# A change to a kernel

A Trainium2 kernel in raw Bass. Each change is traced through the code before it is run; then its result is given, and at the end why.

## The kernel

This version passes the check below. Parts that the changes do not touch are left out, as marked.

~~~python
from contextlib import ExitStack
import concourse.bass as bass
from concourse import mybir
F32 = mybir.dt.float32
BF16 = mybir.dt.bfloat16
I32 = mybir.dt.int32
U32 = mybir.dt.uint32
ALU = mybir.AluOpType
ACT = mybir.ActivationFunctionType
AX = mybir.AxisListType.X
P = 128
D = 256
KC = D // P
NTOK = 64 * 64
NT = NTOK // P
GT = 4
GS = GT * P
NG = NTOK // GS
HEADS = 16
HD = D // HEADS
# ... lines 21 to 30 left out
CHOICES = 8
TD = 16
YB = 8
# ... lines 34 to 45 stand in the diff
class Layer:
    def __init__(self, name, experts, top, hidden, chunks, bias):
        self.name, self.E, self.K, self.H, self.NC, self.bias = name, experts, top, hidden, chunks, bias
        self.MH = hidden // chunks
        self.tiles = -(-(NTOK * top // P + experts - 1) // TD) * TD
# ... lines 51 to 53 left out
L0 = Layer("a", 16, 6, 176, 2, True)
L1 = Layer("b", 64, 8, 96, 1, False)
MT = max(L0.tiles, L1.tiles)
def flamingo(nc, x, ctxT, gates, wqkvT, bqkv, woT, bo, gate0T, gate0b, exp0, exp0b, sh1T, sh3T, sh2T, shb, bs2,
             wkv_w, wkv_u, gate1T, exp1, out):
    qkv_d = nc.dram_tensor("qkv_d", (NG, 3, D, GS), F32).ap()
    o_d = nc.dram_tensor("o_d", (NG, D, GS), F32).ap()
# ... lines 61 to 67 stand in the diff
        def sb_in(stack):
            def sb(name, shape, dt=F32):
                names[name] = names.get(name, 0) + 1
                return stack.enter_context(nc.sbuf_tensor(f"{name}_{names[name]}", shape, dt))
            return sb
        def sem(name):
            return ctx.enter_context(nc.semaphore(name))
        sb = sb_in(ctx)
# ... lines 76 to 79 left out
        ident = sb("ident", [P, P])
        ones = sb("ones", [P, P])
        ones_h = sb("ones_h", [P, P], BF16)
        before = sb("before", [P, P], BF16)
        tgate = sb("tgate", [P, 4])
        stats = sb("stats", [P, NT, 6])
        mean = sb("mean", [P, NT])
# ... lines 87 to 96 stand in the diff
        h_y = sb("h_y", [P, YB, D])
        e_xT = h_y[:].rearrange("p (s c a) d -> p s c (a d)", s=2, c=KC)
# ... lines 99 to 125 left out
        def routing(s_, E):
            r = dict(
# ... lines 128 to 130 left out
                idx=s_("r_idx", [P, GT, CHOICES], U32), sl=s_("r_sl", [P, GT, CHOICES]), ie=s_("r_ie", [P, E]),
                cnt=[s_(f"r_cnt{i}", [P, E]) for i in range(2)], K=[s_(f"r_K{i}", [P, E]) for i in range(2)],
# ... lines 133 to 138 stand in the diff
        with ExitStack() as st:
            s_ = sb_in(st)
            s_("h_x", [P, NB, HB, RW])
            r_l = {"a": routing(s_, L0.E)}
# ... lines 143 to 150 stand in the diff
            e_w2 = s_("e_w2", [P, 3, D])
            e_b = s_("e_b", [P, 6])
            e_bs2 = s_("e_bs2", [P, D])
# ... lines 154 to 159 stand in the diff
            s_ = sb_in(st)
            s_("h_x", [P, NB, HB, RW])
            r_l["b"] = routing(s_, L1.E)
            e_g1 = s_("e_g1", [P, KC, L1.E])
            g1_end = nc.sbuf_base
# ... lines 165 to 174 stand in the diff
            h_hT = s_("h_hT", [P, 2, L0.NC, P])
            with ExitStack() as st1:
# ... lines 177 to 192 stand in the diff
            s_ = sb_in(st)
            s_("h_x", [P, NB, HB, RW])
# ... lines 195 to 214 left out
            k_a = s_("k_a", [P, GT, L0.K * D])
            assert nc.sbuf_base <= nc.sbuf_top - big, (nc.sbuf_base, nc.sbuf_top - big)
        with ExitStack() as st:
            s_ = sb_in(st)
            s_("h_x", [P, NB, HB, RW])
# ... lines 220 to 229 stand in the diff
        const_ready = sem("const_ready")
# ... lines 231 to 257 left out
        op_done = sem("op_done")
        d_in = sem("d_in")
        bo_in = sem("bo_in")
        gate_in = sem("gate_in")
# ... lines 262 to 268 stand in the diff
        g_tr = sem("g_tr")
# ... lines 270 to 283 left out
        lay = {}
        for L in (L0, L1):
# ... lines 286 to 292 stand in the diff
                u_done=sem(f"u_done{n}"),
# ... lines 294 to 296 left out
                ht_done=sem(f"ht_done{n}"),
# ... lines 298 to 309 stand in the diff
        wk_less = sem("wk_less")
# ... lines 311 to 313 left out
        t_in = [sem(f"t_in{s}") for s in range(2)]
        t_done = sem("t_done")
# ... lines 316 to 325 left out
        k_in = sem("k_in")
# ... lines 327 to 329 left out
        out_st = sem("out_st")
# ... lines 331 to 339 left out
        def tiles_of_groups(L, n):
            return NTOK // NG * L.K // P * n + L.E - 1
        SUM_PARTS = {"a": 6, "b": 5}
        sum_at = {"a": {}, "b": {}}
# ... lines 344 to 346 left out
        for t in range(NT - GT):
# ... lines 348 to 354 stand in the diff
            for part in range(SUM_PARTS["a"]):
                while room.get(j, 0) >= (2 if j % 4 == 3 or late else 1):
# ... lines 357 to 359 left out
        halves = [h_x[:, NB - 1].rearrange("p j c -> p (j c)")[:, 0:CHOICES // 2 * D], s_b[:]]
# ... lines 361 to 367 left out
        def voids_landed(eng, g):
            eng.wait_ge(void0_st[g % 2], 16 * sum(voids_of(i + 1) - voids_of(i) for i in range(2 + g % 2, g + 1, 2)))
# ... lines 370 to 387 stand in the diff
                sp.dma_start(dst, src).then_inc(in_sem, 16)
# ... lines 389 to 397 left out
            def x_load(q):
                part = slice(q * NT // 4, (q + 1) * NT // 4)
                sp.dma_start(x_res[:, part, :], x_v[:, part, :]).then_inc(x_in[q], 16)
# ... lines 401 to 412 left out
            def k_load(g, s):
                for t in range(TB):
                    rows = slice(HD * t, HD * t + HD)
                    sp.dma_start(k_diag[s][rows, t], qk_v[bass.ds(g, 1), 0, t].rearrange("a d h n -> (a d) h n"))\
                      .then_inc(kq_in[s], 16)
            def q_load(g, s):
                for t in range(TB):
                    rows = slice(HD * t, HD * t + HD)
                    sp.dma_start(q_pad[s][rows, HEADS:2 * HEADS],
                                 qk_v[bass.ds(g, 1), 2, t].rearrange("a d h n -> (a d) h n")).then_inc(kq_in[s], 16)
# ... lines 423 to 425 left out
            def v_load(g):
                for t in range(TB):
                    sp.dma_start(v_diag[HEADS * t:HEADS * t + HEADS, t],
                                 v_v[bass.ds(g, 1), 1, t].rearrange("a g d n -> (a g) d n")).then_inc(v_in, 16)
# ... lines 430 to 455 left out
            def attended(g):
                sp.wait_ge(o_st[g % 2], 16 * (g // 2 + 2))
                sp.dma_start(d_o[:, g % 2], od_v[g]).then_inc(o_in[g % 2], 16)
            sp.wait_ge(sc_done, NG)
            attended(0)
            sp.dma_start(d_w[:], woT.rearrange("(c p) n -> p c n", p=P)).then_inc(d_in, 16)
# ... lines 462 to 471 left out
            for g in (2, 3):
                sp.wait_ge(op_done, g - 1)
# ... lines 474 to 478 left out
            for g in range(4, NG):
                sp.wait_ge(op_done, g - 1)
                attended(g)
                e = 4 * (g - 4)
# ... lines 483 to 492 stand in the diff
                    e1 = min(e0 + WB, end)
# ... lines 494 to 534 stand in the diff
                        token_in(t)
# ... lines 536 to 542 stand in the diff
                sp.dma_start(w_v[:, g % 2], ctx_v[g]).then_inc(wk_v[g % 2], 16)
            def residual_out(g):
                sp.wait_ge(wk_yu, g + 1)
                cols = slice(g * GT * D, (g + 1) * GT * D)
                sp.dma_start(x_d[:, cols], x_res[:].rearrange("p t d -> p (t d)")[:, cols]).then_inc(x_st, 16)
            sp.dma_start(w_wu[:, 0:KC], wkv_w).then_inc(wk_in, 16)
            sp.dma_start(w_wu[:, KC:2 * KC], wkv_u).then_inc(wk_in, 16)
# ... lines 550 to 557 stand in the diff
                if g + 2 < NG:
# ... lines 559 to 563 left out
            weights1(weight_parts[1])
# ... lines 565 to 581 stand in the diff
            sp.wait_ge(out_st, 16 * NT)
            end_stage(sp, "I1")
# ... lines 584 to 586 left out
        def _(pool):
            pool.memset(ones[:], 1.0)
# ... lines 589 to 595 stand in the diff
            pool.affine_select(out=before[:], in_=ones_h[:], pattern=[[1, P]], compare_op=ALU.is_gt, fill=0.0,
                               base=0, channel_multiplier=-1)
            def count(ap, pattern, base=0, step=0):
# ... lines 599 to 611 stand in the diff
            pool.dma_start(void_d.rearrange("(n p) c -> p n c", p=P), voids).then_inc(void_in, 16)
# ... lines 613 to 631 left out
            def numbers(L):
                count(r_l[L.name]["ie"][:], [[1, L.E]])
# ... lines 634 to 639 stand in the diff
                        voids_landed(pool, g)
# ... lines 641 to 669 stand in the diff
            for L in (L0, L1):
                for name in ("t_done", "u_done", "ht_done", "d_done"):
                    pe.sem_inc(lay[L.name][name], 2)
# ... lines 673 to 698 left out
            pe.wait_ge(in_sem, 16 * n_load["A"])
# ... lines 700 to 795 left out
            def experts_of_tiles(L, nth):
                pe.wait_ge(tiles_done, nth)
# ... lines 798 to 850 left out
            end_stage(pe, "G0")
            def experts(L, w_all):
# ... lines 853 to 864 stand in the diff
# ... lines 865 to 875 left out
                def down(i, s, e):
                    pe.wait_ge(q["ht_ready"], i + 3)
                    pe.wait_ge(q["y_done"], i + YB - 1)
# ... lines 879 to 885 left out
                def body(b, first):
                    known = list(last)
                    for s in range(TD):
                        j = TD * b + s
                        tr(j, s, b)
                        if not (first and s < 1):
                            up(j - 1, (s - 1) % TD, known[s + 3])
                        if s % 4 == 0:
                            known += four_experts(pe, L, TD // 4 * b + s // 4)
                        if not (first and s < 2):
                            turn(j - 2, (s - 2) % TD)
                        if not (first and s < 3):
                            down(j - 3, (s - 3) % TD, known[s + 1])
                    last[:] = known[TD:]
# ... lines 900 to 911 left out
# ... lines 912 to 918 stand in the diff
                        m = pe.matmul(ps[:, h, :], ident[:], k_a[:, 2 * h:2 * h + 2, k * D:(k + 1) * D],
                                      start=(k == 0), stop=(k == L0.K - 1))
# ... lines 921 to 969 left out
        def _(act):
            act.sem_inc(ot_ready, 1)
            for s in range(2):
                act.sem_inc(o_st[s], 16)
            for L in (L0, L1):
                act.sem_inc(lay[L.name]["t_ready"], 2)
                act.sem_inc(lay[L.name]["ht_ready"], 2)
# ... lines 977 to 1004 left out
            act.wait_ge(in_sem, 16 * n_load["A"])
# ... lines 1006 to 1095 left out
            def experts(L):
                q = lay[L.name]
                h1 = L.H // L.NC
                def tr(i, s):
                    act.wait_ge(q["t_done"], i + 3)
# ... lines 1101 to 1103 left out
                def gate(i, s):
# ... lines 1105 to 1111 left out
                def turn(i, s):
                    act.wait_ge(q["ht_done"], i + 3)
# ... lines 1114 to 1137 stand in the diff
                        tr(j, s)
                        if L is L0 and j >= 4:
                            result(j - 4)
                        if not (first and s < 1):
# ... lines 1142 to 1149 stand in the diff
                n = L.tiles
                gate(n - 1, (n - 1) % TD)
# ... lines 1152 to 1163 left out
            def scaled(g, dst):
                for j in range(GT):
                    t = g * GT + j
                    m = act.activation(dst[:, j, 0:D], x_res[:, t, :], ACT.Identity, bias=mean[:, t:t + 1],
                                       scale=rstd[:, t:t + 1])
# ... lines 1169 to 1174 left out
            def rows_normalised(g):
                act.wait_ge(g_scale, g + 1)
                scaled(g, h_x[:, g % NB]).then_inc(g_norm, 1)
# ... lines 1178 to 1218 left out
        def _(dve):
# ... lines 1220 to 1327 left out
            def normalised_rows(L, g):
                q = lay[L.name]
# ... lines 1330 to 1336 stand in the diff
                for j in range(GT):
# ... lines 1338 to 1349 left out
            def chosen_experts(L, g):
                r, shape, K = r_l[L.name], [P, GT, L.E], L.K
# ... lines 1352 to 1399 left out
            def slots_of(L, g):
# ... lines 1401 to 1404 left out
                cnt0, cnt = r["cnt"][g % 2], r["cnt"][1 - g % 2]
                K0, K = r["K"][g % 2], r["K"][1 - g % 2]
                end0, end = r["end"][g % 2], r["end"][1 - g % 2]
# ... lines 1408 to 1421 left out
                dve.tensor_scalar(r["on"][:], r["new"][:], 0.0, None, ALU.is_gt)
# ... lines 1423 to 1432 left out
                dve.tensor_tensor(r["on"][:], r["on"][:], r["d"][:], ALU.mult)
                dve.drain()
                dve.tensor_tensor(r["s"][:], r["s"][:], r["ge"][:], ALU.add)
                dve.tensor_tensor(r["off"][:], r["off"][:], r["on"][:], ALU.add)
                dve.drain()
                dve.tensor_tensor(r["s"][:], r["s"][:], r["m"][:], ALU.mult)
                dve.scalar_tensor_tensor(r["base"][:], cnt[:], 1.0, r["off"][:], ALU.add, ALU.add)
                dve.drain()
                for j in range(GT):
# ... lines 1442 to 1449 stand in the diff
                dve.tensor_scalar(acc, tile_no[:, 0:n], r["endc"][:, 0:1], None, ALU.is_ge)
# ... lines 1451 to 1455 left out
                dve.wait_ge(tiles_sum, nth)
# ... lines 1457 to 1471 left out
                dve.drain()
# ... lines 1473 to 1481 stand in the diff
                dve.wait_ge(op_done, g + 1)
# ... lines 1483 to 1522 left out
            for g in range(NG):
# ... lines 1524 to 1532 left out
                if g + 2 < NG:
# ... lines 1534 to 1564 stand in the diff
                        dve.tensor_tensor(h_gu[:, s % 2, :], ps[:, 2 + s % 2, 0:2 * L.H],
                                          w_bias[:, bass.ds(e * 2 * L.H, 2 * L.H)], ALU.add).then_inc(q["b_done"], 1)
# ... lines 1567 to 1571 left out
# ... lines 1572 to 1584 stand in the diff
                    for (t, part), j in place_a.items():
# ... lines 1586 to 1590 left out
                def first_add_token(t, part):
# ... lines 1592 to 1598 stand in the diff
                        dve.tensor_tensor(c[:, 0:D], c[:, 0:D], c[:, (part - 1) * D:part * D], ALU.add)
                    elif part == 4:
                        dve.drain()
                        dve.scalar_tensor_tensor(x_res[:, t, :], c[:, 0:D], tgate[:, 2:3], x_res[:, t, :],
                                                 ALU.mult, ALU.add).then_inc(t_done, 1)
                    else:
# ... lines 1605 to 1626 stand in the diff
                    known = last + [None] * TD
                    for s in range(TD):
                        j = TD * b + s
                        if not (first and s < 1):
                            hidden(j - 1, (s - 1) % TD, known[s + 3])
# ... lines 1632 to 1639 stand in the diff
                            pick(j)
                        elif s % HB == 2:
                            place_of(s // HB, j // HB)
                        if L is L1:
# ... lines 1644 to 1667 stand in the diff
            experts(L0)
# ... lines 1669 to 1684 left out
            def row_scales(g):
# ... lines 1686 to 1692 stand in the diff
                return ap.rearrange("p b t -> p (b t)")
# ... lines 1694 to 1732 left out
            def residual(g):
                dve.wait_ge(wk_yt, g + 1)
                dve.scalar_tensor_tensor(group_of(g, x_res), ps[:, 0:2, :].rearrange("p a n -> p (a n)"),
                                         tgate[:, 1:2], group_of(g, x_res), ALU.mult, ALU.add).then_inc(wk_yu, 1)
# ... lines 1737 to 1754 left out
            for g in range(NG + 1):
# ... lines 1756 to 1779 left out
                if g:
# ... lines 1781 to 1792 stand in the diff
# ... lines 1793 to 1798 left out
def kernel(**inputs):
# ... lines 1800 to 1836 left out
    for name, v in feeds.items():
        v = np.ascontiguousarray(v)
        arrays[f"in_{name}"] = v
        args.append(nc.dram_tensor(f"in_{name}", v.shape, mybir.dt.from_np(v.dtype), kind="ExternalInput").ap())
    args.append(nc.dram_tensor("out_x", (NTOK, D), F32, kind="ExternalOutput").ap())
# ... lines 1842 to 1844 left out
~~~

## The check

Each version is built for the chip and then run in the instruction-level simulator with its race detector on. The run must end, and the outputs must be finite and agree with the reference within bounds. A version can fail by a data race, a semaphore race, a deadlock, NaN or inf, wrong values, a read of memory that it has not written, or a refusal by the build. The simulator fills memory that was never written with NaN and refuses most reads of bytes that still belong to an earlier tile.

## Change 1, to the kernel above

~~~diff
--- before.py
+++ after.py
@@ -34,12 +34,12 @@
 HB = 4
 NB = TD // HB
 WB = 8
-CH1 = CHOICES + 1
-META = CHOICES + 2 * CH1
-RW = D + META
+YP = 2
+YS = YB // YP
+RW = D + 2 * CHOICES
 RS = NB
-SUM_ROOM = 8
-NB_OF = {"a": NB, "b": NB - 1}
+SUM_ROOM = {"a": 8, "b": 14}
+FAR = 4096
 ROUND = 12582912.0
 VT = YB
 VE = VT
@@ -61,7 +61,7 @@
     x_d = nc.dram_tensor("x_d", (P, NT * D), F32).ap()
     xs_d = {L.name: nc.dram_tensor(f"xs_{L.name}", (L.tiles * P, RW), F32).ap() for L in (L0, L1)}
     void_d = nc.dram_tensor("void_d", (VE * P, RW), F32).ap()
-    y_d = {L.name: nc.dram_tensor(f"y_{L.name}", (NTOK * CHOICES + VE * P, D), F32).ap() for L in (L0, L1)}
+    y_d = {L.name: nc.dram_tensor(f"y_{L.name}", (L.tiles * P, D), F32).ap() for L in (L0, L1)}
     ctx = ExitStack()
     with ctx:
         names = {}
@@ -87,10 +87,10 @@
         rstd = sb("rstd", [P, NT])
         mean_v = sb("mean_v", [P, NT])
         tmp_t = sb("tmp_t", [P, NT])
-        slot_of = sb("slot_of", [P, NT, CHOICES], I32)
+        slot_of = {L.name: sb(f"slot_of_{L.name}", [P, NT, CHOICES], I32) for L in (L0, L1)}
         tile_no = sb("tile_no", [P, MT])
-        lane = sb("lane", [P, 1])
-        tail = sb("tail", [P, NT, CH1 + 1])
+        batch_end = sb("batch_end", [1, MT // HB])
+        need_w = sb("need_w", [1, MT // HB], I32)
         tile_w = sb("tile_w", [1, MT // 4], I32)
         place = {L.name: sb(f"place_{L.name}", [1, 4]) for L in (L0, L1)}
         tile_ef = sb("tile_ef", [P, MT])
@@ -133,6 +133,8 @@
                 end=[s_(f"r_end{i}", [P, E]) for i in range(2)], off=s_("r_off", [P, E]), base=s_("r_base", [P, E]),
                 lim=s_("r_lim", [P, E]), up=s_("r_up", [P, E]), new=s_("r_new", [P, E]), d=s_("r_d", [P, E]),
                 dg=s_("r_dg", [P, E]), on=s_("r_on", [P, E]), endc=s_("r_endc", [P, NG]),
+                part=s_("r_part", [P, E]), first=s_("r_first", [P, NG]),
+                need=s_("r_need", [1, MT // HB]),
                 acc=s_("r_acc", [P, MT]), acc_h=s_("r_acc_h", [P, MT], BF16), fl=s_("r_fl", [P, MT]),
                 word=s_("r_word", [1, MT // 4]))
             return r
@@ -143,8 +145,6 @@
             hot4 = s_("hot4", [P, GT, L0.K, L0.E])
             hot4p = s_("hot4p", [P, GT, L0.K, L0.E])
             r_gb = s_("r_gb", [P, L0.E])
-            d_w = s_("d_w", [P, KC, D])
-            d_o = s_("d_o", [P, 2, KC, GS])
             e_g0 = s_("e_g0", [P, KC, L0.E])
             e_w1 = s_("e_w1", [P, KC, HS])
             e_w3 = s_("e_w3", [P, KC, HS])
@@ -154,6 +154,9 @@
             e_z = s_("e_z", [P, 2, 2 * D])
             e_sg = s_("e_sg", [P, 2, GS])
             e_h = s_("e_h", [P, 3, GS])
+            d_base = nc.sbuf_base
+            d_w = s_("d_w", [P, KC, D])
+            d_o = s_("d_o", [P, 2, KC, GS])
             g0_end = nc.sbuf_base
             assert g0_end <= k_end
         with ExitStack() as st:
@@ -165,10 +168,9 @@
         with ExitStack() as st:
             s_ = sb_in(st)
             h_x = s_("h_x", [P, NB, HB, RW])
-            h_ix = s_("h_ix", [P, NB * HB], I32)
-            h_oh = s_("h_oh", [P, HB, CH1])
-            h_mw = s_("h_mw", [P, HB, 2, CH1])
-            h_sum = s_("h_sum", [P, NB, HB, 2])
+            h_oh = s_("h_oh", [P, HB, CHOICES])
+            h_mw = s_("h_mw", [P, HB, CHOICES])
+            h_sum = s_("h_sum", [P, NB, HB])
             h_xT = s_("h_xT", [P, 2, KC, P])
             h_sg = s_("h_sg", [P, 2, L0.H])
             h_h = s_("h_h", [P, 2, L0.H])
@@ -177,16 +179,20 @@
                 s1 = sb_in(st1)
                 s_b = s1("s_b", [P, CHOICES // 2 * D])
                 s_x = s1("s_x", [P, 2, D])
+                s_s = s1("s_s", [P, D])
                 if nc.sbuf_base < g1_end:
                     s1("gap1", [P, (g1_end - nc.sbuf_base) // 4])
                 w1_base = nc.sbuf_base
                 w_all1 = s1("w_all1", [P, L1.E * L1.W])
                 in_front = (nc.sbuf_top - big - w1_base) // (L1.W * 4)
             h_gu = s_("h_gu", [P, 2, 2 * L0.H])
+            h_c = s_("h_c", [P, 2, L0.K * D])
+            assert nc.sbuf_base <= d_base
+            s_("gap", [P, (d_base - nc.sbuf_base) // 4])
+            h_e = s_("h_e", [P, 2, HB, RW])
+            assert nc.sbuf_base <= g0_end
+            s_("gap2", [P, (g0_end - nc.sbuf_base) // 4])
             w_bias = s_("w_bias", [P, L0.E * 2 * L0.H])
-            h_c = s_("h_c", [P, 2, L0.K * D])
-            if nc.sbuf_base < g0_end:
-                s_("gap", [P, (g0_end - nc.sbuf_base) // 4])
             w_all0 = s_("w_all0", [P, L0.E * L0.W])
             assert nc.sbuf_base <= nc.sbuf_top - big, (nc.sbuf_base, nc.sbuf_top - big)
         with ExitStack() as st:
@@ -220,10 +226,11 @@
             c_a = s_("c_a", [P, GT, CHOICES * D])
             c_x = s_("c_x", [P, GT, D])
             assert nc.sbuf_base <= nc.sbuf_top - big
+        x_ring = {"a": [h_e[:, m] for m in range(2)] + [h_x[:, m] for m in range(NB)],
+                  "b": [h_x[:, m] for m in range(NB - 1)]}
         free_first = -(-(w_end - w1_base) // (L1.W * 4))
         weight_parts = [(free_first, in_front), (0, free_first), (in_front, L1.E)]
         stage_done = sem("stage_done")
-        spacer = sem("spacer")
         in_sem = sem("in_sem")
         in_count = [0]
         x_in = [sem(f"x_in{q}") for q in range(4)]
@@ -262,7 +269,6 @@
         shared_in = sem("shared_in")
         void0_st = [sem(f"void0_st{s}") for s in range(2)]
         diag_zero = sem("diag_zero")
-        front_free = sem("front_free")
         g_var = sem("g_var")
         g_std = sem("g_std")
         g_norm = sem("g_norm")
@@ -286,7 +292,9 @@
             n = L.name
             lay[n] = dict(
                 row_st=[sem(f"row_st{n}{s}") for s in range(RS)],
-                x_in=[sem(f"x_in{n}{s}") for s in range(NB_OF[n])],
+                rows_in=sem(f"rows_in{n}"),
+                need_ready=sem(f"need_ready{n}"),
+                x_in=[sem(f"x_in{n}{s}") for s in range(len(x_ring[n]))],
                 ix_ready=sem(f"ix_ready{n}"),
                 t_done=sem(f"t_done{n}"),
                 t_ready=sem(f"t_ready{n}"),
@@ -298,12 +306,14 @@
                 ht_ready=sem(f"ht_ready{n}"),
                 d_done=sem(f"d_done{n}"),
                 y_done=sem(f"y_done{n}"),
-                y_st=[sem(f"y_st{n}{s}") for s in range(YB)],
+                y_st=[sem(f"y_st{n}{s}") for s in range(YS)],
             )
         s_in = [sem(f"s_in{h}") for h in range(2)]
+        s_free = [sem(f"s_free{h}") for h in range(2)]
         sx_in = sem("sx_in")
         s_done = sem("s_done")
         c_in = [sem(f"c_in{j}") for j in range(GT)]
+        cx_in = sem("cx_in")
         c_done = sem("c_done")
         wk_y = sem("wk_y")
         wk_t = sem("wk_t")
@@ -348,7 +358,7 @@
             late = t // GT == NG - 2
             for L in (L0, L1):
                 each = NTOK // NG * L.K // P // GT
-                sum_at[L.name][t] = tiles_of_groups(L, t // GT + 1) + SUM_ROOM + (each - 2 if late else each) * (t % GT)
+                sum_at[L.name][t] = tiles_of_groups(L, t // GT + 1) + SUM_ROOM[L.name] + (each - 2 if late else each) * (t % GT)
             if t >= 2:
                 sum_at["a"][t] = max(sum_at["a"][t], place_a[t - 2, 4] + 1)
             j = max(j, sum_at["a"][t] + (6 if t % GT == 0 and not late else 4))
@@ -370,18 +380,20 @@
         def four_experts(eng, L, q):
             word = eng.value_load(tile_w[0:1, bass.ds(q, 1)], min_val=0, max_val=(1 << 4 * L.bits) - 1)
             return [(word >> L.bits * k) & (L.E - 1) for k in range(4)]
-        ended_by = {"A": 5, "B": 5, "G0": 4, "H0": 4, "M": 4, "H1": 4, "I1": 4}
+        ended_by = {"A": 5, "B": 5, "G0": 3, "H0": 4, "M": 3, "H1": 4, "I1": 4}
         def wait_stage(eng, name):
             eng.wait_ge(stage_done, sum(ended_by[s] for s in stages[:stages.index(name) + 1]))
         def end_stage(eng, name):
             eng.drain().then_inc(stage_done, 1)
             wait_stage(eng, name)
-        def rows_landed(eng, L):
-            for s in range(NB):
-                eng.wait_ge(lay[L.name]["row_st"][s], 16 * GT * L.K * (NG // NB))
-        def results_landed(eng, L):
-            for s in range(YB):
-                eng.wait_ge(lay[L.name]["y_st"][s], 16 * (L.tiles // YB))
+        def results_landed(eng, L, tiles=None):
+            pairs = -(-(tiles or L.tiles) // YP)
+            for s in range(YS):
+                eng.wait_ge(lay[L.name]["y_st"][s], 16 * (-(-(pairs - s) // YS)))
+        def result_free(eng, L, i):
+            if i >= YB and i % YP == 0:
+                p = i // YP
+                eng.wait_ge(lay[L.name]["y_st"][p % YS], 16 * (p // YS))
         @block.sync
         def _(sp):
             def load(dst, src):
@@ -483,10 +495,7 @@
                 if e < L0.E:
                     sp.dma_start(w_all0[:, e * L0.W:(e + 4) * L0.W].rearrange("p (e n) -> p e n", e=4),
                                  exp0[e:e + 4].rearrange("e p n -> p e n")).then_inc(w_in, 16)
-            sp.wait_ge(front_free, 1)
             load(w_bias[:], exp0b.partition_broadcast(P))
-            rows_landed(sp, L0)
-            end_stage(sp, "G0")
             def weights1(part):
                 e0, end = part
                 while e0 < end:
@@ -494,41 +503,50 @@
                     sp.dma_start(w_all1[:, e0 * L1.W:e1 * L1.W].rearrange("p (e n) -> p e n", e=e1 - e0),
                                  exp1[e0:e1].rearrange("e p n -> p e n")).then_inc(w_in, 16)
                     e0 = e1
-            def of_tokens(L):
-                return y_d[L.name][0:NTOK * CHOICES, :].rearrange("(g t p k) d -> g p t (k d)", g=NG, p=P, k=CHOICES)
             out_v = out.rearrange("(t p) d -> t p d", p=P)
             def token_in(t):
-                if t % GT == 0:
-                    n = tiles_of_groups(L1, t // GT + 1)
-                    for s in range(YB):
-                        sp.wait_ge(lay["b"]["y_st"][s], 16 * ((n - s + YB - 1) // YB))
                 if t:
                     sp.wait_ge(s_done, t)
-                of = of_tokens(L1)[t // GT, :, t % GT, :]
-                for h in range(2):
-                    sp.dma_start(halves[h], of[:, h * CHOICES // 2 * D:(h + 1) * CHOICES // 2 * D]).then_inc(s_in[h], 16)
+                    token_out(t - 1)
                 if t >= 2:
                     sp.wait_ge(out_st, 16 * (t - 1))
                 sp.dma_start(s_x[:, t % 2], x_d[:, t * D:(t + 1) * D]).then_inc(sx_in, 16)
-                if t:
-                    token_out(t - 1)
             def token_out(t):
                 sp.dma_start(out_v[t], s_x[:, t % 2]).then_inc(out_st, 16)
             def slots(L):
                 q = lay[L.name]
-                nb = NB_OF[L.name]
+                ring = x_ring[L.name]
+                nb = len(ring)
                 rows = xs_d[L.name].rearrange("(n p) c -> p n c", p=P)
+                y_rows = y_d[L.name].rearrange("(n j p) d -> n p j d", j=YP, p=P)
                 load_at = {}
                 if L is L1:
                     for t, step in sum_at["b"].items():
-                        load_at.setdefault((step - SUM_ROOM + 3) // HB + nb - 1, []).append(t)
+                        load_at.setdefault((step - 1) // HB + nb, []).append(t)
                 n = L.tiles // HB
-                for m in range(max(n, max(load_at, default=0) + 1)):
+                def store(p):
+                    sp.wait_ge(q["y_done"], YB + YP * (p + 1))
+                    sp.dma_start(y_rows[p], h_y[:, YP * (p % YS):YP * (p % YS) + YP]).then_inc(q["y_st"][p % YS], 16)
+                def staged(m):
+                    first = nb - NB if L is L0 else 0
+                    if m >= first:
+                        sp.wait_ge(q["row_st"][m - first], 16 * GT * L.K * (NG // NB))
+                    else:
+                        sp.wait_ge(op_done, NG)
+                sp.wait_ge(q["need_ready"], 1)
+                for m in range(max(n + nb + 1, max(load_at, default=0) + 1)):
+                    if 0 <= m - nb - 1 < n:
+                        for p in range(HB // YP):
+                            store(HB // YP * (m - nb - 1) + p)
                     if m < n:
                         if m >= nb:
                             sp.wait_ge(q["t_done"], HB * (m - nb + 1) + 2)
                             sp.wait_ge(q["ix_ready"], m - nb + 1)
-                        sp.dma_start(h_x[:, m % nb], rows[:, m * HB:(m + 1) * HB, :]).then_inc(q["x_in"][m % nb], 16)
+                        else:
+                            staged(m)
+                        groups = sp.value_load(need_w[0:1, m:m + 1], min_val=1, max_val=NG)
+                        sp.wait_ge(q["rows_in"], groups)
+                        sp.dma_start(ring[m % nb], rows[:, m * HB:(m + 1) * HB, :]).then_inc(q["x_in"][m % nb], 16)
                     if L is L0 and nb <= m < nb + L1.tiles // VT:
                         sp.dma_start(default_rows1[m - nb], default_tiles).then_inc(void1_st, 16)
                     for t in load_at.get(m, []):
@@ -536,7 +554,6 @@
             slots(L0)
             sp.wait_ge(void1_st, 16 * (L1.tiles // VT))
             end_stage(sp, "H0")
-            y_of = of_tokens(L0)
             def context_in(g):
                 if g >= 2:
                     sp.wait_ge(wk_vu, g - 1)
@@ -550,8 +567,6 @@
             sp.dma_start(e_g1[:], gate1T.rearrange("(c p) n -> p c n", p=P)).then_inc(wk_in, 16)
             context_in(0)
             context_in(1)
-            results_landed(sp, L0)
-            sp.dma_start(k_a[:], y_of[NG - 1, :, :, 0:L0.K * D]).then_inc(k_in, 16)
             for g in range(NG):
                 if g:
                     residual_out(g - 1)
@@ -565,17 +580,13 @@
             sp.wait_ge(x_st, 16 * NG)
             sp.wait_ge(g_norm, 2 * NG)
             weights1(weight_parts[2])
-            rows_landed(sp, L1)
-            end_stage(sp, "M")
             slots(L1)
             end_stage(sp, "H1")
-            results_landed(sp, L1)
             sp.wait_ge(s_done, NT - GT)
             token_out(NT - GT - 1)
             for j in range(GT):
                 t = NT - GT + j
-                sp.dma_start(c_x[:, j], x_d[:, t * D:(t + 1) * D]).then_inc(c_in[j], 16)
-                sp.dma_start(c_a[:, j], of_tokens(L1)[NG - 1, :, j, :]).then_inc(c_in[j], 16)
+                sp.dma_start(c_x[:, j], x_d[:, t * D:(t + 1) * D]).then_inc(cx_in, 16)
             for j in range(GT):
                 sp.wait_ge(c_done, j + 1)
                 sp.dma_start(out_v[NT - GT + j], c_x[:, j]).then_inc(out_st, 16)
@@ -589,7 +600,6 @@
             pool.memset(ones_h[:], 1.0)
             voids = k_diag[0][:].rearrange("p t h n -> p (t h n)")[:, 0:VE * RW].rearrange("p (n c) -> p n c", c=RW)
             pool.memset(voids, 0.0)
-            pool.memset(tail[:], 0.0)
             pool.drain()
             pool.affine_select(out=ident[:], in_=ones[:], pattern=[[-1, P]], compare_op=ALU.is_equal, fill=0.0,
                                base=0, channel_multiplier=1)
@@ -599,13 +609,11 @@
                 pool.iota(ap, pattern=pattern, base=base, channel_multiplier=step,
                           allow_small_or_imprecise_dtypes=True)
             count(tile_no[:], [[1, MT]])
-            count(lane[:], [[0, 1]], step=1)
+            count(batch_end[:], [[HB, MT // HB]], base=HB)
             pool.memset(voids[:, :, D:D + CHOICES], -1.0)
-            count(voids[:, :, RW - 1], [[P, VE]], base=NTOK * CHOICES, step=1)
             for L in (L0, L1):
                 for k in range(4):
                     pool.memset(place[L.name][:, k:k + 1], float(1 << L.bits * k))
-            count(tail[:, :, 1:CH1], [[P * CHOICES, NT], [1, CHOICES]], step=CHOICES)
             pool.drain().then_inc(const_ready, 4)
             pool.memset(k_diag[1][:], 0.0)
             pool.memset(v_diag[:], 0.0)
@@ -634,6 +642,9 @@
                 pool.drain().then_inc(const_ready, 1)
             def dispatch(L):
                 q = lay[L.name]
+                def landed(g):
+                    pool.wait_ge(q["row_st"][g % NB], 16 * GT * L.K * (g // NB + 1))
+                    pool.sem_inc(q["rows_in"], 1)
                 for g in range(NG):
                     pool.wait_ge(g_slot, done[L.name] + g + 1)
                     if L is L0 and g >= 2:
@@ -641,29 +652,56 @@
                     for j in range(GT):
                         for k in range(L.K):
                             pool.indirect_dma_start(
-                                xs_d[L.name], bass.IndirectOffsetOnAxis(ap=slot_of[:, g * GT + j, k:k + 1], axis=0),
+                                xs_d[L.name],
+                                bass.IndirectOffsetOnAxis(ap=slot_of[L.name][:, g * GT + j, k:k + 1], axis=0),
                                 h_x[:, g % NB, j, :], None).then_inc(q["row_st"][g % NB], 16)
-            def experts(L):
-                q = lay[L.name]
-                def body(b):
-                    for s in range(TD):
-                        i = TD * b + s
-                        pool.wait_ge(q["y_done"], i + YB + 1)
-                        pool.sem_inc(spacer, 1)
-                        pool.indirect_dma_start(
-                            y_d[L.name], bass.IndirectOffsetOnAxis(ap=h_ix[:, s:s + 1], axis=0),
-                            h_y[:, s % YB, :], None).then_inc(q["y_st"][s % YB], 16)
-                for b in range(0, L.tiles // TD):
-                    body(b)
+                    if g:
+                        landed(g - 1)
+                landed(NG - 1)
+            def choice(L, dst, t, k):
+                tiles = min(-(-tiles_of_groups(L, t // GT + 1) // YP) * YP, L.tiles)
+                return pool.indirect_dma_start(
+                    dst, None, y_d[L.name][0:tiles * P, :],
+                    bass.IndirectOffsetOnAxis(ap=slot_of[L.name][:, t, k:k + 1], axis=0))
+            def first_tokens():
+                for t in range(NT - GT):
+                    if t % GT == 0:
+                        results_landed(pool, L0, tiles_of_groups(L0, t // GT + 1))
+                    if t >= 2:
+                        pool.wait_ge(t_done, t - 1)
+                    for k in range(L0.K):
+                        choice(L0, h_c[:, t % 2, k * D:(k + 1) * D], t, k).then_inc(t_in[t % 2], 16)
+            def last_first_tokens():
+                results_landed(pool, L0)
+                for j in range(GT):
+                    for k in range(L0.K):
+                        choice(L0, k_a[:, j, k * D:(k + 1) * D], NT - GT + j, k).then_inc(k_in, 16)
+            def tokens():
+                half = CHOICES // 2
+                for t in range(NT - GT):
+                    if t % GT == 0:
+                        results_landed(pool, L1, tiles_of_groups(L1, t // GT + 1))
+                    for h in range(2):
+                        if t:
+                            pool.wait_ge(s_free[h], t)
+                        for k in range(half):
+                            choice(L1, halves[h][:, k * D:(k + 1) * D], t, h * half + k).then_inc(s_in[h], 16)
+            def last_tokens():
+                results_landed(pool, L1)
+                for j in range(GT):
+                    for k in range(CHOICES):
+                        choice(L1, c_a[:, j, k * D:(k + 1) * D], NT - GT + j, k).then_inc(c_in[j], 16)
             pool.wait_ge(sc_done, NG)
             numbers(L0)
             end_stage(pool, "B")
             dispatch(L0)
-            experts(L0)
+            first_tokens()
             wait_stage(pool, "H0")
+            last_first_tokens()
             dispatch(L1)
-            experts(L1)
-            results_landed(pool, L1)
+            tokens()
+            wait_stage(pool, "H1")
+            last_tokens()
             wait_stage(pool, "I1")
         @block.tensor
         def _(pe):
@@ -853,12 +891,13 @@
                 q = lay[L.name]
                 h1 = L.H // L.NC
                 def tr(i, s, b):
-                    nb = NB_OF[L.name]
+                    nb = len(x_ring[L.name])
+                    rows = x_ring[L.name][i // HB % nb]
                     if s % HB == 0:
                         pe.wait_ge(q["x_in"][i // HB % nb], 16 * (i // HB // nb) + 16)
                     for c in range(KC):
                         m = pe.transpose(ps[:, s % 2, c * P:(c + 1) * P],
-                                         h_x[:, i // HB % nb, s % HB, c * P:(c + 1) * P], ident[:])
+                                         rows[:, s % HB, c * P:(c + 1) * P], ident[:])
                     m.then_inc(q["t_done"], 1)
                 def up(i, s, e):
                     pe.wait_ge(q["t_ready"], i + 3)
@@ -912,7 +951,7 @@
             experts(L0, w_all0)
             end_stage(pe, "H0")
             def last_choices_summed():
-                pe.wait_ge(k_in, 16)
+                pe.wait_ge(k_in, 16 * GT * L0.K)
                 pe.wait_ge(wk_yu, 2)
                 for h in range(2):
                     for k in range(L0.K):
@@ -1114,24 +1153,13 @@
                     act.wait_ge(q["d_done"], i + 1)
                     act.copy(h_hT[0:h1, s % 2, 0:L.NC, :].rearrange("p j n -> p (j n)"),
                              ps[0:h1, 4 + s % 2, 0:L.NC * P]).then_inc(q["ht_ready"], 1)
-                def token_in(t):
-                    if t % GT == 0:
-                        n = tiles_of_groups(L0, t // GT + 1)
-                        for s in range(YB):
-                            act.wait_ge(lay["a"]["y_st"][s], 16 * ((n - s + YB - 1) // YB))
-                    if t >= 2:
-                        act.wait_ge(t_done, t - 1)
-                    act.dma_start(h_c[:, t % 2], y_tok[t // GT, :, t % GT, 0:L0.K * D]).then_inc(t_in[t % 2], 16)
-                y_tok = y_d["a"][0:NTOK * CHOICES].rearrange("(g j p k) d -> g p j (k d)", j=GT, p=P, k=CHOICES)
-                first_tokens = {step: t for t, step in sum_at["a"].items()} if L is L0 else {}
                 def result(i):
                     s = i % TD
-                    if i >= YB:
-                        act.wait_ge(q["y_st"][s % YB], 16 * (i // YB))
+                    result_free(act, L, i)
                     act.wait_ge(q["ix_ready"], i // HB + 1)
                     act.wait_ge(q["d_done"], i + 3)
                     act.activation(h_y[:, s % YB, :], ps[:, 6 + s % 2, 0:D], ACT.Copy,
-                                   scale=h_sum[:, s // HB, s % HB, 0:1]).then_inc(q["y_done"], 1)
+                                   scale=h_sum[:, s // HB, s % HB:s % HB + 1]).then_inc(q["y_done"], 1)
                 def body(b, first):
                     for s in range(TD):
                         j = TD * b + s
@@ -1142,8 +1170,6 @@
                             gate(j - 1, (s - 1) % TD)
                         if not (first and s < 2):
                             turn(j - 2, (s - 2) % TD)
-                        if j in first_tokens:
-                            token_in(first_tokens[j])
                 act.preload_act_table(ACT.Silu)
                 for b in range(L.tiles // TD):
                     body(b, b == 0)
@@ -1330,7 +1356,6 @@
                 part = slice(g * GT, g * GT + GT)
                 if g >= NB:
                     dve.wait_ge(q["row_st"][g % NB], 16 * GT * L.K * (g // NB))
-                dve.tensor_copy(h_x[:, g % NB, :, RW - CH1 - 1:RW], tail[:, part, :])
                 dve.wait_ge(g_std, done[L.name] + g + 1)
                 dve.reciprocal(rstd[:, part], rstd[:, part])
                 dve.drain()
@@ -1442,8 +1467,22 @@
                     dve.max(r["sl"][:, j, :], r["s"][:, j, :])
                 dve.scalar_tensor_tensor(r["lim"][:], K[:], float(P), cnt[:], ALU.mult, ALU.subtract)
                 dve.drain()
-                dve.tensor_scalar(slot_of[:, g * GT:g * GT + GT, :], r["sl"][:], -1.0, None, ALU.add)\
+                dve.scalar_tensor_tensor(r["part"][:], r["off"][:], 1.0 / P, K[:], ALU.mult, ALU.add)
+                dve.tensor_scalar(slot_of[L.name][:, g * GT:g * GT + GT, :], r["sl"][:], -1.0, None, ALU.add)\
                    .then_inc(g_slot, 1)
+                dve.drain()
+                dve.tensor_reduce(r["first"][:, g:g + 1], r["part"][:], AX, ALU.min)
+            def groups_needed(L):
+                r, n = r_l[L.name], L.tiles // HB
+                need = r["need"][0:1, 0:n]
+                dve.drain()
+                dve.tensor_scalar(need, batch_end[0:1, 0:n], r["first"][0:1, 0:1], 1.0, ALU.is_ge, ALU.add)
+                dve.drain()
+                for g in range(1, NG - 1):
+                    dve.scalar_tensor_tensor(need, batch_end[0:1, 0:n], r["first"][0:1, g:g + 1], need,
+                                             ALU.is_ge, ALU.add)
+                    dve.drain()
+                dve.tensor_copy(need_w[0:1, 0:n], need).then_inc(lay[L.name]["need_ready"], 1)
             def tiles_of_experts(L, nth):
                 r, E, n = r_l[L.name], L.E, L.tiles
                 acc = r["acc"][:, 0:n]
@@ -1473,9 +1512,10 @@
                 dve.tensor_copy(tile_w[:, 0:n // 4], r["word"][0:1, 0:n // 4])
             def no_rows_yet(L):
                 r = r_l[L.name]
-                for ap in (r["cnt"][0], r["K"][0], r["end"][0], r["off"], r["lim"]):
+                for ap in (r["cnt"][0], r["K"][0], r["end"][0], r["lim"]):
                     dve.memset(ap[:], 0.0)
-                dve.memset(r["base"][:], 1.0)
+                dve.memset(r["off"][:], float(P * FAR))
+                dve.memset(r["base"][:], float(P * FAR + 1))
                 if L.K < CHOICES:
                     dve.memset(h_x[:, :, :, D + CHOICES + L.K:D + 2 * CHOICES], 0.0)
             def attended(g):
@@ -1534,31 +1574,28 @@
                     chosen_experts(L0, g + 2)
                 if g + 3 < NG:
                     normalised_rows(L0, g + 3)
+            groups_needed(L0)
             tiles_of_experts(L0, 1)
-            dve.drain().then_inc(front_free, 1)
             end_stage(dve, "G0")
             def experts(L):
                 q = lay[L.name]
-                nb = NB_OF[L.name]
+                nb = len(x_ring[L.name])
                 def compare(i):
                     slot = i // HB % nb
                     dve.wait_ge(q["x_in"][slot], 16 * (i // HB // nb) + 16)
-                    dve.tensor_tensor(h_oh[:, :, 0:CHOICES], h_x[:, slot, :, D:D + CHOICES],
+                    dve.tensor_tensor(h_oh[:], x_ring[L.name][slot][:, :, D:D + CHOICES],
                                       tile_ef[:, bass.ds(i, HB)].unsqueeze(2).to_broadcast([P, HB, CHOICES]),
                                       ALU.is_equal)
                 def pick(i):
                     dve.drain()
-                    dve.tensor_tensor(h_mw[:], h_x[:, i // HB % nb, :, D + CHOICES:RW].rearrange("p j (v k) -> p j v k", v=2),
-                                      h_oh[:].unsqueeze(2).to_broadcast([P, HB, 2, CH1]), ALU.mult)
+                    dve.tensor_tensor(h_mw[:], x_ring[L.name][i // HB % nb][:, :, D + CHOICES:RW], h_oh[:], ALU.mult)
                 def place_of(m, nth):
                     dve.drain()
                     if L is L0 and nth >= NB:
-                        dve.wait_ge(q["y_done"], YB + HB * (nth - 1))
-                    dve.reduce_sum(h_sum[:, m].rearrange("p j v -> p (j v)"),
-                                   h_mw[:].rearrange("p j v k -> p (j v) k"), AX)
-                    dve.drain()
-                    dve.tensor_copy(h_ix[:, HB * m:HB * m + HB], h_sum[:, m, :, 1]).then_inc(q["ix_ready"], 1)
-                    dve.drain()
+                        dve.wait_ge(q["y_done"], YB + HB * (nth - NB + 1))
+                    dve.reduce_sum(h_sum[:, m], h_mw[:], AX).then_inc(q["ix_ready"], 1)
+                    if L is L1:
+                        dve.drain()
                 def hidden(i, s, e):
                     if L.bias:
                         dve.wait_ge(q["u_done"], i + 3)
@@ -1572,13 +1609,11 @@
                     dve.wait_ge(q["s_done"], i + 1)
                     dve.tensor_tensor(h_h[:, s % 2, 0:L.H], src, h_sg[:, s % 2, 0:L.H], ALU.mult)\
                        .then_inc(q["h_done"], 1)
-                def result(i, s, used):
-                    if used is not None:
-                        dve.wait_ge(q["y_st"][s % YB], 16 * used)
-                        dve.sem_inc(spacer, 1)
+                def result(i, s):
+                    result_free(dve, L, i)
                     dve.wait_ge(q["d_done"], i + 3)
                     dve.tensor_scalar(h_y[:, s % YB, :], ps[:, 6 + s % 2, 0:D],
-                                      h_sum[:, s // HB, s % HB, 0:1], None, ALU.mult)\
+                                      h_sum[:, s // HB, s % HB:s % HB + 1], None, ALU.mult)\
                        .then_inc(q["y_done"], 1)
                 adds_at = {}
                 if L is L0:
@@ -1592,7 +1627,7 @@
                     c = h_c[:, t % 2]
                     if part < 2:
                         half, three = slice(part * 384, part * 384 + 384), slice(768 + part * 384, 1152 + part * 384)
-                        dve.wait_ge(t_in[t % 2], 16 * (t // 2) + 16)
+                        dve.wait_ge(t_in[t % 2], 16 * L0.K * (t // 2 + 1))
                         dve.tensor_tensor(c[:, half], c[:, half], c[:, three], ALU.add)
                     elif part < 4:
                         dve.drain()
@@ -1605,22 +1640,25 @@
                         dve.drain()
                         dve.bn_stats(stats[:, t, :], x_res[:, t, :])
                 def add_token(t, part):
-                    gate = tgate[:, 3:4]
                     x_t = s_x[:, t % 2, :]
-                    if part < 2:
-                        a = halves[part]
-                        dve.wait_ge(s_in[part], 16 * t + 16)
+                    if part in (0, 2):
+                        a = halves[part // 2]
+                        dve.wait_ge(s_in[part // 2], 16 * CHOICES // 2 * (t + 1))
                         dve.tensor_tensor(a[:, 0:2 * D], a[:, 0:2 * D], a[:, 2 * D:4 * D], ALU.add)
-                    elif part == 2:
+                    elif part == 1:
+                        a = halves[0]
                         dve.drain()
-                        dve.tensor_tensor(halves[0][:, 0:2 * D], halves[0][:, 0:2 * D], halves[1][:, 0:2 * D], ALU.add)
+                        dve.tensor_tensor(s_s[:], a[:, 0:D], a[:, D:2 * D], ALU.add).then_inc(s_free[0], 1)
                     elif part == 3:
+                        a = halves[1]
                         dve.drain()
-                        dve.tensor_tensor(halves[0][:, 0:D], halves[0][:, 0:D], halves[0][:, D:2 * D], ALU.add)
+                        dve.tensor_tensor(s_s[:], s_s[:], a[:, 0:D], ALU.add)
+                        dve.drain()
+                        dve.tensor_tensor(s_s[:], s_s[:], a[:, D:2 * D], ALU.add).then_inc(s_free[1], 1)
                     else:
                         dve.wait_ge(sx_in, 16 * t + 16)
                         dve.drain()
-                        dve.scalar_tensor_tensor(x_t, halves[0][:, 0:D], gate, x_t, ALU.mult, ALU.add)\
+                        dve.scalar_tensor_tensor(x_t, s_s[:], tgate[:, 3:4], x_t, ALU.mult, ALU.add)\
                            .then_inc(s_done, 1)
                 last = [None] * 4
                 def body(b, first):
@@ -1632,8 +1670,7 @@
                         if L.bias and s % 4 == 0:
                             known[s + 4:s + 8] = four_experts(dve, L, TD // 4 * b + s // 4)
                         if L is L1 and not (first and s < 3):
-                            used = TD // YB * b + (s - 3) // YB
-                            result(j - 3, (s - 3) % TD, None if first and s < 3 + YB else used)
+                            result(j - 3, (s - 3) % TD)
                         if s % HB == 0:
                             compare(j)
                         elif s % HB == 1:
@@ -1644,24 +1681,20 @@
                             for t, part in adds_at.get(j, []):
                                 add_token(t, part)
                     last[:] = known[TD:]
-                dve.memset(h_oh[:], 1.0)
-                dve.drain()
                 body(0, True)
                 for b in range(1, L.tiles // TD):
                     body(b, False)
                 n = L.tiles
-                used = n // YB - 1
                 if L is L1:
-                    result(n - 3, (n - 3) % TD, used)
+                    result(n - 3, (n - 3) % TD)
                 hidden(n - 1, (n - 1) % TD, last[3])
                 if L is L1:
-                    result(n - 2, (n - 2) % TD, used)
-                    result(n - 1, (n - 1) % TD, used)
-                if L is L0:
-                    for j in sorted(adds_at):
-                        if j >= n:
-                            for t, part in adds_at[j]:
-                                first_add_token(t, part)
+                    result(n - 2, (n - 2) % TD)
+                    result(n - 1, (n - 1) % TD)
+                for j in sorted(adds_at):
+                    if j >= n:
+                        for t, part in adds_at[j]:
+                            (first_add_token if L is L0 else add_token)(t, part)
             dve.memset(h_hT[:], 1.0)
             dve.wait_ge(in_sem, 16 * n_load["H0"])
             dve.drain()
@@ -1686,7 +1719,6 @@
                 part = slice(g * GT, g * GT + GT)
                 if g >= NB:
                     dve.wait_ge(lay["b"]["row_st"][g % NB], 16 * GT * L1.K * (g // NB))
-                dve.tensor_copy(h_x[:, g % NB, :, RW - CH1 - 1:RW], tail[:, part, :])
                 dve.wait_ge(g_std, NG + g + 1)
                 scale_of(part).then_inc(g_scale, 1)
             def flat(ap):
@@ -1781,12 +1813,14 @@
                     chosen_experts(L1, g - 1)
                 if g == NG:
                     slots_of(L1, g - 1)
+            groups_needed(L1)
             tiles_of_experts(L1, 2)
             end_stage(dve, "M")
             experts(L1)
             end_stage(dve, "H1")
             for j in range(GT):
-                dve.wait_ge(c_in[j], 32)
+                dve.wait_ge(c_in[j], 16 * CHOICES)
+                dve.wait_ge(cx_in, 16 * GT)
                 dve.tensor_tensor(c_a[:, j, 0:4 * D], c_a[:, j, 0:4 * D], c_a[:, j, 4 * D:8 * D], ALU.add)
                 dve.drain()
                 dve.tensor_tensor(c_a[:, j, 0:2 * D], c_a[:, j, 0:2 * D], c_a[:, j, 2 * D:4 * D], ALU.add)
~~~

### Trace

1. The diff, in order.
- Constants: `RW` 282 to 272, `YP=2`, `YS=4`, `SUM_ROOM` per layer, `FAR`.
- `y_d` becomes slot-ordered, `L.tiles*P` rows.
- `slot_of` is per layer; `batch_end`, `need_w`, `r_part`, `r_first`, `r_need` are added; `tail`, `lane`, `h_ix` go.
- Layout: `d_w`/`d_o` move to `d_base`; `h_e` lies over them; `h_c` and `w_bias` move; `s_s` is added.
- Semaphores: `rows_in`, `need_ready`, `s_free`, `cx_in` are added; `y_st` shrinks to 4; `front_free` and `spacer` go.
- SP leaves the ends of G0 and M, stores `h_y` in pairs, and loads batches once `rows_in` allows.
- Pool scatters rows, then gathers results into `h_c`, `k_a`, `halves`, `c_a`.
- DVE: `groups_needed`, a new split of `add_token`, new waits.

2. Sizes. NG=8, NB=4. L0 has 192+15=207 tiles, rounded to 208; L1 has 256+63=319, rounded to 320. `need_w` has 80 words, against 52 and 80 batches. The void view needs 8*272 floats, less than before. The SBUF total cannot be formed, since `big` and the weight widths are left out.

3. Does `groups_needed` compute a safe bound? `part = off/P + K` reads as the open tile's index plus 1, and `batch_end >= first[g]` adds a group when the batch reaches or passes that tile. The values run 1 to 8, inside `min_val=1, max_val=NG`. Experts without rows hold `FAR`, so the minimum skips them; 524289 is exact in fp32. How `d` is formed stands in left-out lines; since `off` is increased by `on*d`, `d` is an increment. The drain before the reduce orders `part`.

4. Can SP load a batch early? `landed(g)` waits `16*GT*L.K*(g//NB+1)` and only then increments `rows_in`, so SP's wait carries the scatter completions. L0 ring slots 0 and 1 are `h_e`, over `d_w`/`d_o`, guarded by `op_done >= NG`; `h_e` is 8704 bytes against 2048+8192. Slots 2 to 5 are `h_x`, guarded by 16*4*6*2=768. L1 uses `h_x` 0 to 2, guarded by 1024. For a reused slot, `t_done` and `ix_ready` cover both readers, because `ix_ready` follows the drained `pick`.

5. The `h_y` ring. Tile 8 gives p=4 and waits `y_st[0] >= 16`, the store of pair 0. `store(p)` waits `YB+2(p+1)`, consistent with PE's `i + YB - 1` for two PSUM banks. For L0 at m=7, SP stores batch 0 and then loads batch 7, which needs batch 1 transposed; ACT's `result(3)` comes at step 7 and batch 1 is already loaded. The last store falls at m=58, inside `range(59)`. For L1, m=4 stores batch 0, whose last result comes at step 6 from loaded batch 1. No cycle here.

6. `h_sum` reuse in L0: nth=4 waits y_done 12, that is four results of batch 0. For L1 the DVE drains after the sum, so the later `result` reads landed bytes.

7. Token sums in L1. Token 0 has bound 95 and step 109. Pool needs 48 pairs landed; SP stores batch 23 at m=27. `token_in(0)` comes at m=108//4+3=30, whose load needs batch 27, tiles 108 to 111. The exact steps of the add parts are left out; steps from 109 leave room. The last token has step 287+14+18=319, and the new trailing loop runs its parts past 320. `s_free[h]` follows the last read of each half; `s_in` counts 64 per token, matching `16 * CHOICES // 2`.

8. Stage counts. With SP out of G0 and M they fall to 3. Could SP's H0 increment satisfy a G0 wait? SP needs every `y_done` first, which needs the others inside H0. That closes it.

9. `first_tokens` writes `h_c` over G0 memory only after `results_landed`, hence within H0. `k_a` is gathered after `wait_stage(pool, "H0")`, and PE waits 16*24 on `k_in`.

10. `c_a`: who else touches its bytes? Its I1 stack holds `h_x` and then `c_a`, 32768 bytes per partition, starting where `h_x` ends. In the H stack, after the same `h_x`, come `h_oh` 128, `h_mw` 128, `h_sum` 64, `h_xT` 2048, `h_sg` 1408, `h_h` 1408, `h_hT` 2048: 7232 bytes. Then `s_b` takes 4096, to 11328, and `s_x` takes 2048, to 13376. `c_a[:, 1]` covers 8192 to 16384, so `s_x` lies wholly inside it.

11. When is `s_x` last read? SP runs `end_stage(sp, "H1")`, then `sp.wait_ge(s_done, NT - GT)`, then `token_out(27)`, a DMA reading `s_x[:, 1]`, bytes 12352 to 13376. This is issued after H1 has ended. `token_out(26)` reads `s_x[:, 0]`, and no wait before H1 shows its completion either: the `out_st` wait in `token_in(27)` covers only 26 stores, up to token 25.

12. What holds Pool back? `wait_stage(pool, "H1")`, `results_landed(pool, L1)`, then gathers into `c_a[:, 0]` and `c_a[:, 1]`. Neither wait covers `out_st` 27 or 28. The Trainium skill's DMA page says DMAs from SP and GpSimd interleave on the same engines, and that nothing but a completion semaphore orders them. Stage H1 counts SP's drain before `token_out(27)` even exists.

13. Did the removed lines hide this order? Formerly `c_a` was loaded by SP itself, after `token_out(27)` on the same queue. The skill's DMA page says that, within one queue of one engine, an earlier descriptor has finished reading when a later one completes. That gave a store-before-overwrite order that Pool's queue does not give. The first `c_a` writes, j=0, miss `s_x`; the k=3 and k=4 gathers of j=1 hit it.

14. Rank. The places traced before this close on printed waits, apart from the left-out formation of `d` and of the add steps. The unordered pair, `token_out(27)`'s read of `s_x` and Pool's gather into `c_a[:, 1]`, has no ordering line on any schedule. Forecast: the race detector reports a data race there, even if the store happens to win in time.

Verdict before the run: it fails with a data race (chance of passing: 13 in 100).

### Result

The version failed with a data race.

~~~text
RaceCondition: Single-core race (core 0)
WRITE(c_a_1) without proper synchronization with prior op READ(s_x_1) that updates out_st to 448, but this WRITE only waited on out_st >= 432. Both are SDMA packets (numbered per (queue, engine) ring, over the whole run, in the order their producers registered them): prior is packets on HWDGE queue of SP (qSPDynamicHW) engines 0,1,2,3,4,5,6,7,8,9,10,11,12,13,14,15 (#748 on engine 0); current is packets on SWDGE queue 0 (qPoolDynamic) engines 0,1,2,3,4,5,6,7,8,9,10,11,12,13,14,15 (#887 on engine 0): different DMA queues, and nothing but a waited semaphore orders packets across queues. Remedy: w [cut]
Prior Instruction I-2922 :  SP DMACopy wait:S[s_done]>=28 out=[dt.float32@out_x_set+884736:[[256, 128], [1, 256]]] in=[dt.float32@s_x_1_set+256:[[512, 128], [1, 256]]] queue=qSPDynamicHW mode=Copy oob_is_err=True cce_op=AluOpType.bypass single_packet=False ant_dge_precooked=True  update:S[out_st]+=16
Current Instruction I-5840 :  PL DMACopy out=[dt.float32@c_a_1_set+3072:[[8192, 128], [1, 256]]] in=[dt.float32@y_b_set:[[256, 40960], [1, 256]], dt.int32@slot_of_b_1_set+236:[[256, 128], [1, 1]], R[Pool_last_index_5838]] queue=qPoolDynamic mode=Copy oob_is_err=True cce_op=AluOpType.bypass single_packet=False ant_dge_precooked=False  update:S[c_in1]+=16
~~~

## Trying a fix

Steps 10 to 13 found it. I-2922 is `token_out(27)` reading `s_x[:, 1]`, which takes `out_st` to 448; I-5840 is Pool's k=4 gather into `c_a[:, 1]`, credited with 432. Pool must wait for all 28 stores before its first `c_a` gather.

~~~diff
--- before.py
+++ after.py
@@ -702,4 +702,5 @@
             tokens()
             wait_stage(pool, "H1")
+            pool.wait_ge(out_st, 16 * (NT - GT))
             last_tokens()
             wait_stage(pool, "I1")
~~~

The count 16*28 is 448, so both halves of `s_x` are read before any `c_a` gather. SP issues `token_out(27)` without waiting for Pool, so no cycle arises. The four later `out_st` increments follow `c_done`, hence `c_in` and this wait, so they are ordered after it. The flagged gather stands near the end; the remaining risk is a second fault in the last gathers or sums, or wrong values. Chance of passing: 88 in 100.

The patched version passed the check.

The run confirms that the wait removes the reported race in the simulator; the patched version was not run on a chip. The patch cures the fault and keeps the change.

"Before its first `c_a` gather" is earlier than needed: the j=0 gathers miss `s_x`, so the wait could precede j=1. "Without waiting for Pool" is false: `s_done` rests on gathers of `tokens()`, all ahead of the new wait.

## Why change 1 failed

The rule, in the message and on the Trainium skill's DMA page, is that only a waited completion semaphore orders DMAs on different queues. Before the change SP loaded `c_a` itself, behind `token_out` on the same queue, so each ring's write came after the earlier read. Pool's queue lacks that order. A chip could be harmed too: token 27's output could take gathered rows (not run).

The trace in hindsight. The forecast was right. Steps 10 to 12 decided it, from the byte overlap and the missing wait.

Step 11 is false in "no wait before H1 shows its completion either" for `token_out(26)`: the message credits 432, which is 27*16. Likely this comes through `sx_in`, since `token_in(27)` queues the `s_x` load behind `token_out(26)`. Step 12 repeats it in "Neither wait covers `out_st` 27 or 28": only the 28th is uncovered.

Step 13 says "the k=3 and k=4 gathers of j=1 hit it": k=5, bytes 13312 to 14336, also hits the last 64 bytes of `s_x`.

Steps 3 and 7 rested partly on left-out lines. The patched version, which adds one wait, passes, and that settles their doubts for the simulator.

To carry over. When a DMA load moves to another engine's queue, check each buffer whose bytes it overlays for a DMA still reading them, above all one issued after the stage barrier that the new queue waits on.
